# A change to a kernel

A Trainium2 kernel in raw Bass. Each change is traced through the code before it is run; then its result is given, and at the end why.

## The inputs

The reference program's inputs, by name, type and shape:

~~~text
L0_attn_x: float32 [4, 1024, 128]
L0_attn_wq: float32 [128, 128]
L0_attn_wk: float32 [128, 128]
L0_attn_wv: float32 [128, 128]
L0_attn_wo: float32 [128, 128]
L0_attn_bo: float32 [128]
L0_attn_cw1: float32 [16, 32, 1]
L0_attn_cb1: float32 [16, 32]
L0_attn_cw2: float32 [16, 32, 32]
L0_attn_cb2: float32 [16, 32]
L0_attn_cw3: float32 [16, 1, 32]
L0_attn_cb3: float32 [16, 1]
L0_ffn_router_w: float32 [8, 128]
L0_ffn_w1: float32 [8, 128, 512]
L0_ffn_b1: float32 [8, 512]
L0_ffn_w2: float32 [8, 512, 128]
L0_ffn_b2: float32 [8, 128]
L1_attn_Wqkv: float32 [384, 128]
L1_attn_Wout: float32 [128, 128]
L1_attn_alpha: float32 [16, 4]
L1_attn_beta: float32 [16, 4]
L1_ffn_Wqkv: float32 [6, 128, 3072]
L1_ffn_q_scale: float32 [6, 64]
L1_ffn_k_scale: float32 [6, 64]
L1_ffn_Wo: float32 [6, 1024, 128]
L1_ffn_ln_g: float32 [6, 128]
L1_ffn_ln_b: float32 [6, 128]
L1_ffn_W1: float32 [6, 128, 682]
L1_ffn_b1: float32 [6, 682]
L1_ffn_W2: float32 [6, 341, 128]
L1_ffn_b2: float32 [6, 128]
~~~

## The kernel

This version passes the check below. Parts that the changes do not touch are left out, as marked.

~~~python
from contextlib import ExitStack, contextmanager
import numpy as np
import concourse.bass as bass
from concourse import mybir
F32 = mybir.dt.float32
BF16 = mybir.dt.bfloat16
I32 = mybir.dt.int32
ALU = mybir.AluOpType
ACT = mybir.ActivationFunctionType
AX = mybir.AxisListType
P = 128
D = 128
BATCH = 4
SEQ = 1024
NT = BATCH * SEQ // P
TB = SEQ // P
@contextmanager
def stage_semaphores(nc, prefix):
    taken = []
    def sem(name):
        taken.append(nc.alloc_semaphore(name=f"{prefix}_{name}"))
        return taken[-1]
# ... lines 23 to 25 left out
def layernorm_rows(nc, name, src, dst, const, residual=False, first=None, last=None):
    with ExitStack() as ctx:
        sem = ctx.enter_context(stage_semaphores(nc, name))
# ... lines 29 to 76 left out
def local_attention_stage(nc, y_all, const, dram):
    H, DH, WIN = 16, 8, 7
    PAD = WIN // 2
    WH = WIN * H
    with ExitStack() as ctx:
        def sb(name, shape, dt=F32):
            return ctx.enter_context(nc.sbuf_tensor("a_" + name, shape, dt))
        sem = ctx.enter_context(stage_semaphores(nc, "a"))
        ident = const["ident"]
# ... lines 86 to 94 left out
        kt = sb("kt", [P, SEQ + 2 * PAD])
# ... lines 96 to 123 left out
        xin_ready, xt_turned, xt_ready, q_done, qkv_ready, prod_ready, prod_used, sc_done = (
            sem(s) for s in ("xin_ready", "xt_turned", "xt_ready", "q_done", "qkv_ready", "prod_ready", "prod_used", "sc_done"))
        sc_ready, sub_ready, exp_ready, fw_ready, fw_turned, fwt_ready, spread_done, out_done, stored = (
            sem(s) for s in ("sc_ready", "sub_ready", "exp_ready", "fw_ready", "fw_turned", "fwt_ready", "spread_done", "out_done", "stored"))
        conn_dram = nc.dram_tensor("a_conn_scratch", (WIN, H), F32, kind="Internal").ap()
        with nc.Block() as block:
# ... lines 130 to 147 left out
            def _(eng):
                eng.wait_ge(w_in, 16 * W_DMAS)
                with eng.Fori(0, BATCH) as b:
# ... lines 151 to 159 left out
                    for w in range(WIN):
                        eng.wait_ge(prod_ready, b * 2 * WIN + w + 1)
                        for t in range(TB):
                            mm = eng.matmul(pa[:, t // 4, (t % 4) * WH + w * H:(t % 4) * WH + (w + 1) * H],
                                            prod[w % 2][:, t * P:(t + 1) * P], head_sum[:, :], start=True, stop=True,
                                            skip_group_check=True)
# ... lines 166 to 172 left out
                    for w in range(WIN + 1):
# ... lines 174 to 180 left out
                        if w >= 1:
                            eng.wait_ge(prod_ready, b * 2 * WIN + WIN + w)
                            for t in range(TB):
                                mm = eng.matmul(pd[:, t // 4, (t % 4) * P:(t % 4 + 1) * P], prod[w % 2][:, t * P:(t + 1) * P],
                                                wo[:, :], start=(w == 1 and t % 4 == 0), stop=(w == WIN),
                                                skip_group_check=True)
                            mm.then_inc(prod_used, 1)
                    eng.sem_inc(out_done, 1)
            @block.scalar
            def _(eng):
# ... lines 191 to 196 left out
                with eng.Fori(0, BATCH) as b:
                    eng.wait_ge(xt_turned, b + 1)
                    eng.activation(xt[:, :], pa[:].rearrange("p a b -> p (a b)"), ACT.Copy).then_inc(xt_ready, 1)
                    for k, (dst, ps) in enumerate(((qt[:, :], pb), (kt[:, PAD:PAD + SEQ], pc), (vt[:, PAD:PAD + SEQ], pd))):
                        eng.wait_ge(q_done, 3 * b + k + 1)
                        eng.activation(dst, ps[:].rearrange("p a b -> p (a b)"), ACT.Copy,
                                       scale=(float(1.0 / np.float32(np.sqrt(DH))) if k == 0 else 1.0)).then_inc(qkv_ready, 1)
# ... lines 204 to 208 left out
                    eng.activation(sc[:], sc[:], ACT.Exp).then_inc(exp_ready, 1)
                    eng.wait_ge(fw_turned, b + 1)
                    eng.activation(fwt[:, :], pb[0:WH].rearrange("p a b -> p (a b)"), ACT.Copy).then_inc(fwt_ready, 1)
            @block.vector
            def _(eng):
# ... lines 214 to 225 left out
                eng.tensor_tensor(h2[:], h2[:], cb2[:, :].unsqueeze(1).broadcast_to((H, WIN, 32)), ALU.add).then_inc(h_ready, 1)
# ... lines 227 to 241 left out
                eng.tensor_scalar(conn[:, :], conn[:, :], crec[:, 0:1], None, ALU.mult).then_inc(conn_ready, 1)
# ... lines 243 to 247 left out
                with eng.Fori(0, BATCH) as b:
                    rows = y_all[:, bass.ds(b * TB, TB), :]
                    eng.tensor_copy(xin[:], rows).then_inc(xin_ready, 1)
                    for w in range(WIN):
# ... lines 252 to 255 left out
                        eng.tensor_tensor(prod[w % 2][:, :], qt[:, :], kt[:, w:w + SEQ], ALU.mult).then_inc(prod_ready, 1)
# ... lines 257 to 260 left out
                    eng.tensor_tensor(sc[:], sc[:], smax[:].unsqueeze(2).broadcast_to((P, TB, WIN, H)), ALU.subtract).then_inc(sub_ready, 1)
                    eng.wait_ge(exp_ready, b + 1)
# ... lines 263 to 272 left out
                    eng.tensor_tensor(fw[:], fw[:], rec[:].unsqueeze(2).broadcast_to((P, TB, WIN, H)), ALU.mult).then_inc(fw_ready, 1)
                    for w in range(WIN):
# ... lines 275 to 279 left out
                        eng.tensor_tensor(prod[(w + 1) % 2][:, :], (pa, pc)[w % 2][:].rearrange("p a b -> p (a b)"),
                                          vt[:, w:w + SEQ], ALU.mult).then_inc(prod_ready, 1)
# ... lines 282 to 285 left out
def experts_stage(nc, y_all, const, dram):
# ... lines 287 to 289 left out
    with ExitStack() as ctx:
        def sb(name, shape, dt=F32):
            return ctx.enter_context(nc.sbuf_tensor("b_" + name, shape, dt))
        sem = ctx.enter_context(stage_semaphores(nc, "b"))
        ident = const["ident"]
        router = sb("router", [P, E])
        ones = sb("ones", [P, P])
        before = sb("before", [P, P])
# ... lines 298 to 323 left out
        py = [ctx.enter_context(nc.psum_tensor(f"b_py{k}", [P, 4, D], F32)) for k in range(2)]
        pm = [ctx.enter_context(nc.psum_tensor(f"b_pm{k}", [P, 512], F32)) for k in range(2)]
        c_in, ones_ready, xin_ready, turned, xt_ready, routed, logit_ready = (
            sem(s) for s in ("c_in", "ones_ready", "xin_ready", "turned", "xt_ready", "routed", "logit_ready"))
        sub_ready, exp_ready, count_ready, total_ready, eq_ready, rank_ready, ranks_read = (
            sem(s) for s in ("sub_ready", "exp_ready", "count_ready", "total_ready", "eq_ready", "rank_ready", "ranks_read"))
        w_in = [sem("w_in0"), sem("w_in1")]
        expert_used, h_done, gelu_done, y_done, part_done = (
            sem(s) for s in ("expert_used", "h_done", "gelu_done", "y_done", "part_done"))
# ... lines 333 to 337 left out
        with nc.Block() as block:
            @block.sync
            def _(eng):
                eng.dma_start(router[:, :], dram["b_router"]).then_inc(c_in, 16)
                eng.dma_start(before[:, :], dram["b_before"]).then_inc(c_in, 16)
                def step(b, e, m, u, n):
# ... lines 344 to 348 left out
                    eng.dma_start(b2[u][:, :], dram["L0_ffn_b2"][one].broadcast_to((P, D))).then_inc(w_in[u], 16)
# ... lines 350 to 359 left out
            def _(eng):
                eng.wait_ge(c_in, 32)
                with eng.Fori(0, NT // 2) as pair:
                    for u in range(2):
                        n = pair * 2 + u
                        eng.wait_ge(xin_ready, n + 1)
                        eng.wait_ge(xt_ready, pair * 2)
                        eng.transpose(pm[u][:, 0:P], xin[u][:, :], ident[:, :]).then_inc(turned, 1)
                eng.wait_ge(xt_ready, NT)
                for n in range(NT):
                    mm = eng.matmul(ph[0][:, n * E:(n + 1) * E], xt[:, n * P:(n + 1) * P], router[:, :], start=True, stop=True,
                                    skip_group_check=True)
# ... lines 372 to 381 left out
                eng.matmul(ph[2][:, 0:NT * E], ones[:, :], flat, start=True, stop=True).then_inc(rank_ready, 1)
# ... lines 383 to 400 left out
            def _(eng):
                with eng.Fori(0, NT // 2) as pair:
                    for u in range(2):
                        n = pair * 2 + u
                        eng.wait_ge(turned, n + 1)
                        eng.activation(xt[:, bass.ds(n * P, P)], pm[u][:, 0:P], ACT.Copy).then_inc(xt_ready, 1)
                eng.wait_ge(routed, 1)
                eng.activation(score[:].rearrange("p b e t -> p b t e"), ph[0][:, 0:NT * E].rearrange("p (b t e) -> p b t e", b=BATCH, t=TB),
                               ACT.Copy).then_inc(logit_ready, 1)
                eng.wait_ge(sub_ready, 1)
                eng.activation(score[:], score[:], ACT.Exp).then_inc(exp_ready, 1)
# ... lines 412 to 420 left out
            def _(eng):
                with eng.Fori(0, NT // 2) as pair:
                    for u in range(2):
                        n = pair * 2 + u
                        eng.wait_ge(turned, pair * 2)
# ... lines 426 to 432 left out
                eng.wait_ge(exp_ready, 1)
# ... lines 434 to 444 left out
                with eng.Fori(0, 30) as k:
# ... lines 446 to 449 left out
                    eng.tensor_reduce(count[:, :], above[:], AX.X, ALU.add).then_inc(count_ready, 1)
# ... lines 451 to 460 left out
                eng.tensor_reduce(count[:, :], above[:], AX.X, ALU.add).then_inc(count_ready, 1)
# ... lines 462 to 482 left out
                def step(b, e, m, u, n):
                    eng.wait_ge(w_in[u], (n + 1) * (16 * W_DMAS))
                    for half in range(2):
                        tiles = slice(4 * half, 4 * half + 4)
                        eng.wait_ge(y_done, m * 2 + half + 1)
                        eng.tensor_tensor(part[:, tiles, :], py[half][:], b2[u][:, :].unsqueeze(1).broadcast_to((P, 4, D)), ALU.add).then_inc(part_done, 1)
# ... lines 489 to 495 left out
                    eng.sem_inc(expert_used, 1)
                pairs(eng, step)
def fourier_attention_stage(nc, y_all, const, dram):
    H, DH = 16, 8
# ... lines 500 to 504 left out
    with ExitStack() as ctx:
        def sb(name, shape, dt=F32):
            return ctx.enter_context(nc.sbuf_tensor("c_" + name, shape, dt))
        sem = ctx.enter_context(stage_semaphores(nc, "c"))
        ident = const["ident"]
# ... lines 510 to 533 left out
        on = sb("on", [P, TB, D])
# ... lines 535 to 551 left out
        c_in, zeroed, f_done, f_ready, parts_ready, out_dram_done, placed = (
            sem(s) for s in ("c_in", "zeroed", "f_done", "f_ready", "parts_ready", "out_dram_done", "placed"))
        xin_ready, turned, xt_ready, qkv_done, qkv_ready, hi_ready = (
            sem(s) for s in ("xin_ready", "turned", "xt_ready", "qkv_done", "qkv_ready", "hi_ready"))
        s1_ready, mx_done, negm_ready, m_turned, m_ready, m_out, m_in = (
            sem(s) for s in ("s1_ready", "mx_done", "negm_ready", "m_turned", "m_ready", "m_out", "m_in"))
        vg_ready, s2_ready, exp_done, pv_done, o_read, o_turned, on_ready = (
            sem(s) for s in ("vg_ready", "s2_ready", "exp_done", "pv_done", "o_read", "o_turned", "on_ready"))
        on_turned, ont_ready, out_done, batch_done = (
            sem(s) for s in ("on_turned", "ont_ready", "out_done", "batch_done"))
# ... lines 562 to 568 left out
        with nc.Block() as block:
            @block.sync
            def _(eng):
# ... lines 572 to 574 left out
                for r in range(PARTS):
                    eng.dma_start(qp[ROWS + 8 * r:ROWS + 8 * r + 8, :, :],
                                  dram["c_query_basis"][Q_PART[r]].unsqueeze(1).broadcast_to((8, H, SEQ))).then_inc(c_in, 16)
# ... lines 578 to 581 left out
                for r in range(PARTS):
                    eng.dma_start(kp[ROWS + 8 * r:ROWS + 8 * r + 8, :, :],
                                  k_dram[K_PART[r]].rearrange("(h d) t -> d h t", d=DH)).then_inc(placed, 16)
                eng.wait_ge(placed, 16 * PARTS)
                with eng.Fori(0, BATCH) as b:
# ... lines 587 to 591 left out
                    for r in range(PARTS):
                        eng.dma_start(qp[8 * r:8 * r + 8, :, :], q_dram[Q_PART[r]].rearrange("(h d) t -> d h t", d=DH)).then_inc(placed, 16)
                        eng.dma_start(kp[8 * r:8 * r + 8, :, :], k_dram[K_PART[r]].rearrange("(h d) t -> d h t", d=DH)).then_inc(placed, 16)
# ... lines 595 to 603 left out
            def _(eng):
                eng.memset(vg[:], 0.0)
                eng.memset(ve[:], 1.0)
                eng.drain().then_inc(zeroed, 1)
            @block.tensor
            def _(eng):
# ... lines 610 to 614 left out
                with eng.Fori(0, BATCH) as b:
# ... lines 616 to 630 left out
                    def body(g, G, maxima):
                        live = g is not None
                        for c in range(max(N1 if maxima else 0, N2 + LAG if live else 0)):
                            if maxima and c < N1:
# ... lines 635 to 641 left out
                                eng.matmul(ps[:, bank, 0:nk], qp[0:FEAT, bass.ds(head, 1), qt * P:(qt + 1) * P].rearrange("p a q -> p (a q)"),
                                           kp[0:FEAT, bass.ds(head, 1), k0:k0 + nk].rearrange("p a q -> p (a q)"),
                                           start=not diag, stop=True, skip_group_check=True).then_inc(s1_ready, 1)
# ... lines 645 to 671 left out
                        if live:
                            for blk in range(2):
# ... lines 674 to 678 left out
                                mm.then_inc(o_turned, 1)
                        if maxima:
# ... lines 681 to 683 left out
                            eng.transpose(ps[0:GROUP * TB, MB, 0:P], negm[:, :], ident[:, :]).then_inc(m_turned, 1)
# ... lines 685 to 698 left out
            def _(eng):
                eng.wait_ge(f_done, 1)
                eng.activation(kf[:, :], flat(ps[:, 0:2, :]), ACT.Copy).then_inc(f_ready, 1)
                eng.drain()
                eng.activation(kparts[:, 0, :], kf[:, :], ACT.Copy).then_inc(hi_ready, 1)
                eng.wait_ge(zeroed, 1)
                with eng.Fori(0, BATCH) as b:
                    eng.wait_ge(turned, b + 1)
                    eng.activation(xt[:, :], flat(ps[:, 0:2, :]), ACT.Copy).then_inc(xt_ready, 1)
                    for k, (dst, parts) in enumerate(((qf, qparts), (kf, kparts))):
# ... lines 709 to 712 left out
                        eng.activation(dst[:, :], flat(ps[:, 2 + 2 * k:4 + 2 * k, :]), ACT.Copy,
                                       scale=(float(DH) ** -0.5 if k == 0 else 1.0)).then_inc(qkv_ready, 1)
                        eng.drain()
                        eng.activation(parts[:, 0, :], dst[:, :], ACT.Copy).then_inc(hi_ready, 1)
# ... lines 717 to 721 left out
                    def body(g, G, maxima):
                        if g is not None:
                            eng.wait_ge(pv_done, G * N2)
                            eng.activation(vg[:, :, :, 0:DH + 1].rearrange("p t h d -> p t h d"),
                                           ve[:, :, bass.ds(g * GROUP, GROUP), :], ACT.Copy).then_inc(vg_ready, 1)
# ... lines 727 to 734 left out
                    eng.activation(ont[:, :], flat(ps[:, 0:2, :]), ACT.Copy).then_inc(ont_ready, 1)
            @block.vector
            def _(eng):
# ... lines 738 to 745 left out
                eng.sem_inc(parts_ready, 1)
                with eng.Fori(0, BATCH) as b:
# ... lines 748 to 751 left out
                    eng.sem_inc(parts_ready, 1)
                    def body(g, G, maxima):
                        live = g is not None
                        for c in range(max(N1 if maxima else 0, N2 + LAG if live else 0)):
                            if maxima and c < N1:
                                hh, (qt, k0, nk, diag) = c // len(S1), S1[c % len(S1)]
                                eng.wait_ge(s1_ready, (G + 1) * N1 + c + 1)
                                eng.tensor_reduce(mx[:, hh, qt, k0 // 512:k0 // 512 + 1], ps[:, S1B[c % 2], 0:nk], AX.X, ALU.max).then_inc(mx_done, 1)
# ... lines 760 to 763 left out
                        if live:
                            for blk in range(2):
                                eng.wait_ge(o_turned, 2 * G + blk + 1)
# ... lines 767 to 772 left out
                        if maxima:
# ... lines 774 to 777 left out
                            eng.tensor_scalar(negm[:, :].rearrange("p (h t) -> p h t", t=TB), mx[:, :, :, 0], -1.0, None, ALU.mult).then_inc(negm_ready, 1)
# ... lines 779 to 791 left out
def local_transformer_stage(nc, xw, const, dram):
    LAYERS, HEADS, DH, WIN = 6, 16, 64, 32
    INNER = HEADS * DH
# ... lines 795 to 797 left out
    with ExitStack() as ctx:
        def sb(name, shape, dt=F32):
            return ctx.enter_context(nc.sbuf_tensor("d_" + name, shape, dt))
        sem = ctx.enter_context(stage_semaphores(nc, "d"))
        ident, neg_half = const["ident"], const["neg_half"]
# ... lines 803 to 809 left out
        qk_scale_rows = sb("qk_scale_rows", [P, 2, 2, DH])
        rot_base = sb("rot_base", [P, 2, 2, TB, DH])
        rot = sb("rot", [P, 2, 2, TB, DH])
# ... lines 813 to 819 left out
        qk_raw = sb("qk_raw", [P, 2, HEADS, DH])
        qk_sq = sb("qk_sq", [P, 2, HEADS, DH])
        qk_part = [sb(f"qk_part{p}", [P, 2, HEADS, DH]) for p in range(2)]
        qk_swap = sb("qk_swap", [P, 2, HEADS, DH])
        sq_sum = sb("sq_sum", [P, 2 * HEADS])
# ... lines 825 to 842 stand in the diff
        last_a = sb("last_a", [P, 1])
        last_f = sb("last_f", [P, 1])
        stats = sb("stats", [P, 6])
        mv = sb("mv", [P, 2])
        var_eps = sb("var_eps", [P, 1])
# ... lines 848 to 852 left out
        lin = sb("lin", [P, FF])
        hid = sb("hid", [P, FF])
        hid_t = sb("hid_t", [P, 3, P])
        ysum = sb("ysum", [P, D])
# ... lines 857 to 862 stand in the diff
        begun, xn0, lnv0, lnr0 = sem("begun"), sem("xn0"), sem("lnv0"), sem("lnr0")
        xin_ready, tx_ready, xs_ready = sem("xin_ready"), sem("tx_ready"), sem("xs_ready")
        qk_ready, v_ready, t_ready, sq_ready = sem("qk_ready"), sem("v_ready"), sem("t_ready"), sem("sq_ready")
# ... lines 866 to 873 stand in the diff
        hid_ready, f5_ready, hidt_ready, w2_ready, y_done = (
            sem("hid_ready"), sem("f5_ready"), sem("hidt_ready"), sem("w2_ready"), sem("y_done"))
        layer_end = {e: sem("end_" + e) for e in ("pe", "act", "dve", "pool", "sp")}
        def end_layer(eng, who, ended):
            eng.drain()
            eng.sem_inc(layer_end[who], 1)
            eng.wait_ge(tab_in, 64)
# ... lines 881 to 896 stand in the diff
        with nc.Block() as block:
            @block.sync
            def _(eng):
                for dst, src in ((rot_base, "rot_base"), (mask, "d_mask"), (ident_b, "ident_b"), (keep, "d_keep")):
                    eng.dma_start(dst[:], dram[src]).then_inc(tab_in, 16)
                def load_qkv(layer):
                    eng.dma_start(wqkv[:, :], dram["L1_ffn_Wqkv"][bass.ds(layer - 1, 1)].rearrange("l d n -> (l d) n")).then_inc(wqkv_in, 16)
                def load_others(layer):
                    one = bass.ds(layer - 1, 1)
                    eng.dma_start(qk_scale_rows[:].rearrange("p a b d -> p (a b d)"),
                                  dram["d_qk_scale"][one].broadcast_to((P, 4 * DH))).then_inc(scale_in, 16)
                    eng.dma_start(wo[:, :, :], dram["L1_ffn_Wo"][one].rearrange("l (c p) n -> p (l c) n", p=P)).then_inc(w_in, 16)
                    eng.dma_start(w1[:, :], dram["L1_ffn_W1"][one].rearrange("l d n -> (l d) n")).then_inc(w_in, 16)
                    eng.dma_start(w2[:, 0:2, :], dram["L1_ffn_W2"][one, 0:256].rearrange("l (c p) n -> p (l c) n", p=P)).then_inc(w_in, 16)
                    eng.dma_start(w2[0:FF - 256, 2, :], dram["L1_ffn_W2"][one, 256:FF].rearrange("l p n -> (l p) n")).then_inc(w_in, 16)
                    eng.dma_start(b1_rows[:, :], dram["L1_ffn_b1"][one].broadcast_to((P, 2 * FF))).then_inc(w_in, 16)
# ... lines 913 to 925 stand in the diff
                def slot(l, i, n, p, live):
                    a, s, f, g = live(0), live(1), live(2), live(3)
                    def qk(c):
                        if c == 0:
                            eng.wait_ge(xs_ready, n + 1)
                            if s:
                                eng.wait_ge(qk_evac, 4 * n)
                            if f:
                                eng.wait_ge(v_evac, 2 * (n - 1))
                        elif c == 1 and f:
                            eng.wait_ge(t_evac, 4 * (n - 1))
                        elif c == 3:
                            eng.wait_ge(qk_evac, 4 * n + 1)
                        eng.matmul(ring[c % 3][:, :], xs_a[p][:, :], wqkv[:, c * 512:(c + 1) * 512],
                                   start=True, stop=True).then_inc(qk_ready, 1)
                    def turn(c):
                        if c == 0:
# ... lines 943 to 945 left out
                            elif f:
                                eng.wait_ge(t_evac, 4 * (n - 1))
                                eng.wait_ge(v_evac, 2 * (n - 1))
# ... lines 949 to 962 left out
                    def score_pair(j):
                        if j == 0:
# ... lines 965 to 968 left out
                            for odd in range(2):
                                eng.matmul(sp[:, odd, :, :], ident_b[:, :],
                                           mask[:, bass.ds((i + TB - 1) % TB, 1), :].broadcast_to((P, 8, 2 * WIN)),
                                           start=True, stop=False, skip_group_check=True)
                        for odd in range(2):
                            r = 64 * odd
                            for w in range(4):
                                mm = eng.matmul(sp[32 * w:32 * w + 32, odd, j, :], qt[r:r + 64, j, 32 * w:32 * w + 32],
                                                kt[1 - p][r:r + 64, j, 32 * w:32 * w + 64],
                                                start=False, stop=True, skip_group_check=True, tile_position=(r, 32 * w))
# ... lines 979 to 982 left out
                    if first(i):
                        eng.wait_ge(wqkv_in, 16 * (l + 1))
                        eng.wait_ge(tab_in, 64)
                        eng.wait_ge(xin_ready, n + 1)
                        eng.transpose(small[:, TX, :], xin[0][:, :], ident[:, :]).then_inc(tx_ready, 1)
# ... lines 988 to 1001 stand in the diff
                        eng.wait_ge(x1_ready, n - 2)
                        eng.transpose(small[:, F13, :], x1[:, :], ident[:, :]).then_inc(f1_ready, 1)
                    if a:
                        qk(3)
# ... lines 1006 to 1009 left out
                    if g:
                        eng.wait_ge(xsf_ready, n - 2)
                        eng.transpose(small[:, F2Y, :], xs_f[:, :], ident[:, :]).then_inc(f2_ready, 1)
# ... lines 1013 to 1015 left out
                    if g:
                        eng.wait_ge(xnf_ready, n - 2)
                        eng.transpose(small[:, F13, :], xnf[:, :], ident[:, :]).then_inc(f3_ready, 1)
                    if s:
                        values(1)
                    if a and live(-1):
# ... lines 1022 to 1024 left out
                        eng.transpose(small[:, TX, :], xin[1 - p][:, :], ident[:, :]).then_inc(tx_ready, 1)
# ... lines 1026 to 1038 left out
                    if g:
                        eng.wait_ge(hid_ready, n - 2)
                        for c, (lo, w) in enumerate(FFC):
                            mm = eng.transpose(op[0:w, c, :], hid[:, lo:lo + w], ident[:, :])
# ... lines 1043 to 1046 left out
                    if g:
                        eng.wait_ge(hidt_ready, n - 2)
                        if a and live(-1):
                            eng.wait_ge(xs_ready, n + 2)
                        for c, (lo, w) in enumerate(FFC):
# ... lines 1052 to 1068 stand in the diff
            def _(eng):
# ... lines 1070 to 1083 stand in the diff
                        eng.wait_ge(t_ready, 4 * (n - 1) + c + 1)
                        half = c // 2
                        src = ring[(c + 1) % 3][:, :].rearrange("p (j t) -> p j t", t=P)
# ... lines 1087 to 1092 stand in the diff
                            eng.wait_ge(ss_ready, n)
                        for c in range(4):
                            eng.wait_ge(qk_ready, 4 * n + c + 1)
                            eng.activation(qk_raw[:, c // 2, 8 * (c % 2):8 * (c % 2) + 8, :].rearrange("p h d -> p (h d)"),
# ... lines 1097 to 1102 stand in the diff
                        eng.drain()
                        eng.activation(kt[p][:, :, 0:WIN], kt[1 - p][:, :, P:P + WIN], ACT.Copy,
                                       scale=keep[:, bass.ds((i + TB - 1) % TB, 1)]).then_inc(kcarry, 1)
                    if s:
                        for c in range(2):
# ... lines 1108 to 1127 stand in the diff
                        w = FFC[2][1]
                        eng.activation(hid_t[0:w, 2, :], op[0:w, 2, :], ACT.Copy)
                        eng.drain().then_inc(hidt_ready, 1)
# ... lines 1131 to 1145 stand in the diff
                    eng.tensor_copy(dst[64:128, 0:1], last[64:128, :])
                    eng.drain()
                    eng.tensor_scalar(last[64:128, :], src[64:128, P - 1:P], keep[64:128, bass.ds(i % TB, 1)], None, ALU.mult)
                    eng.drain().then_inc(done, 1)
                def slot(l, i, n, p, live):
                    a, s, f, g = live(0), live(1), live(2), live(3)
# ... lines 1152 to 1154 left out
                    if first(i):
                        eng.wait_ge(scale_in, 16 * (l + 1))
                        eng.wait_ge(tab_in, 64)
                        eng.wait_ge(zeroed, 1)
                        for which in range(2):
                            for cs in range(2):
                                eng.tensor_tensor(rot[:, which, cs, :, :], rot_base[:, which, cs, :, :],
                                                  qk_scale_rows[:, which, cs:cs + 1, :].broadcast_to((P, TB, DH)), ALU.mult)
                        eng.drain().then_inc(tables, 1)
# ... lines 1164 to 1179 stand in the diff
                            eng.wait_ge(t_ready, 4 * (n - 1))
                        eng.tensor_tensor(part[:, 0], qk_raw[:, 0],
                                          rot[:, 0, 0, bass.ds(i % TB, 1), :].broadcast_to((P, HEADS, DH)), ALU.mult)
# ... lines 1183 to 1195 stand in the diff
                        eng.drain()
                        eng.bn_aggr(mv[:, :], stats[:, :])
                        eng.drain()
                        eng.tensor_scalar(var_eps[:, :], mv[:, 1:2], 1e-5, None, ALU.add).then_inc(var_ready, 1)
                        eng.wait_ge(rstd_ready, n - 2)
                        eng.tensor_scalar(xnf[:, :], small[:, F2Y, :], mv[:, 0:1], rstd[:, 0:1], ALU.subtract, ALU.mult).then_inc(xnf_ready, 1)
                    if g:
                        eng.wait_ge(f3_ready, n - 2)
                        eng.tensor_scalar(xnf_t[:, :], small[:, F13, :], ln_gb[:, 0:1], ln_gb[:, 1:2], ALU.mult, ALU.add).then_inc(xnft_ready, 1)
                    if a:
                        eng.wait_ge(qk_evac, 4 * n + 4)
                        eng.tensor_tensor(part[:, 1], qk_raw[:, 1],
                                          rot[:, 1, 0, bass.ds(i % TB, 1), :].broadcast_to((P, HEADS, DH)), ALU.mult)
                    if g:
                        eng.wait_ge(w1_ready, n - 2)
                        eng.tensor_tensor(gate_in[:, :], op[:, 4:8, :].rearrange("p c t -> p (c t)")[:, 0:FF], b1_rows[:, FF:], ALU.add)
                        eng.tensor_tensor(lin[:, :], op[:, 0:4, :].rearrange("p c t -> p (c t)")[:, 0:FF], b1_rows[:, 0:FF], ALU.add)
                        eng.drain().then_inc(gate_ready, 1)
                    if a and live(-1):
# ... lines 1215 to 1218 left out
                    if g:
                        eng.wait_ge(gelu_ready, n - 2)
                        eng.tensor_tensor(hid[:, :], lin[:, :], gate[:, :], ALU.mult).then_inc(hid_ready, 1)
# ... lines 1222 to 1226 left out
                    if g:
                        eng.wait_ge(w2_ready, n - 2)
                        eng.tensor_tensor(ysum[:, :], small[:, F2Y, :], b2_rows[:, :], ALU.add)
                        eng.drain()
                        eng.tensor_tensor(xw[:, bass.ds(i - 3, 1), :].rearrange("p a d -> p (a d)"), ysum[:, :], x1[:, :], ALU.add).then_inc(y_done, 1)
                    if s:
                        eng.wait_ge(s_ready, n)
                        eng.tensor_reduce(smax[:], sp[:].rearrange("p o j k -> p (o j) k"), AX.X, ALU.max)
                        eng.drain()
                        eng.tensor_tensor(probs[:], sp[:].rearrange("p o j k -> p (o j) k"), smax[:, :].unsqueeze(2).broadcast_to((P, HEADS, 2 * WIN)),
                                          ALU.subtract).then_inc(sub_ready, 1)
                    if a:
                        eng.wait_ge(swap_ready, n + 1)
                        flat = part[:].rearrange("p a h d -> p (a h d)")
                        eng.tensor_tensor(flat, flat, qk_swap[:].rearrange("p a h d -> p (a h d)"), ALU.add)
                        eng.drain()
                    if a:
                        eng.wait_ge(rn_ready, n + 1)
                        heads = part[:].rearrange("p a h d -> p (a h) d")
                        eng.tensor_tensor(heads, heads, rnorm[:, :].unsqueeze(2).broadcast_to((P, 2 * HEADS, DH)),
                                          ALU.mult).then_inc(rope_ready, 1)
# ... lines 1248 to 1254 stand in the diff
                def slot(l, i, n, p, live):
                    a, s, f, g = live(0), live(1), live(2), live(3)
                    def squares(which):
                        raw = qk_raw[:, which].rearrange("p h d -> p (h d)")
                        return eng.tensor_tensor(qk_sq[:, which].rearrange("p h d -> p (h d)"), raw, raw, ALU.mult)
# ... lines 1260 to 1271 stand in the diff
                            eng.wait_ge(ss_ready, n)
                        squares(0)
                    if g:
                        eng.wait_ge(var_ready, n - 2)
                        eng.tensor_tensor(rstd[:, :], var_eps[:, :], neg_half[:, 0:1], ALU.pow).then_inc(rstd_ready, 1)
                    if a and live(-1):
                        eng.wait_ge(tx_ready, n + 1)
                        row = xw[:, bass.ds(i + 1, 1), :].rearrange("p a d -> p (a d)")
                        eng.tensor_tensor(xin[1 - p][:, :], row, ones[:, :], ALU.mult).then_inc(xin_ready, 1)
                    if a:
                        eng.wait_ge(qk_evac, 4 * n + 4)
                        squares(1).then_inc(sq_ready, 1)
                        if s:
                            eng.wait_ge(rope_ready, n)
                        hd = DH // 2
                        for which in range(2):
                            for out, src in ((0, hd), (hd, 0)):
                                eng.tensor_tensor(qk_swap[:, which, :, out:out + hd], qk_raw[:, which, :, src:src + hd],
                                                  rot[:, which, 1, bass.ds(i % TB, 1), out:out + hd].broadcast_to((P, HEADS, hd)),
                                                  ALU.mult)
                        eng.drain().then_inc(swap_ready, 1)
                    if a:
                        eng.wait_ge(ss_ready, n + 1)
                        eng.tensor_tensor(rnorm[:, :], sq_clip[:, :], neg_half[:, 0:2 * HEADS], ALU.pow).then_inc(rn_ready, 1)
                slots(eng, "pool", slot)
STAGES = (local_attention_stage, experts_stage, fourier_attention_stage, local_transformer_stage,)
def build(nc, dram, out):
    with ExitStack() as ctx:
        def sb(name, shape, dt=F32):
            return ctx.enter_context(nc.sbuf_tensor(name, shape, dt))
        x_all = sb("x_all", [P, NT, D])
        y_all = sb("y_all", [P, NT, D])
        const = {"ident": sb("ident", [P, P]), "neg_half": sb("neg_half", [P, 64])}
        made = ctx.enter_context(nc.semaphore("made"))
        with nc.Block() as block:
            @block.sync
            def _(eng):
                eng.dma_start(const["ident"][:, :], dram["ident"]).then_inc(made, 16)
# ... lines 1310 to 1403 left out
~~~

## The check

Each version is built for the chip and then run in the instruction-level simulator with its race detector on. The run must end, and the outputs must be finite and agree with the reference within bounds. A version can fail by a data race, a semaphore race, a deadlock, NaN or inf, wrong values, a read of memory that it has not written, or a refusal by the build. The simulator fills memory that was never written with NaN and refuses most reads of bytes that still belong to an earlier tile. The race detector takes semaphore waits and drains, with what follows from them, as order. Queue order serves between TensorE's matmuls and transposes, except in the row-tile case below; on another engine it does not order a compute instruction's write after an earlier compute instruction's read, whatever the distance. It also counts as data races, when nothing orders them, two engines on one PSUM bank and 32-partition quadrant, reads included; two matmuls from different row tiles of one tiling mode into one bank and quadrant; and two Pool instructions in which different Q7 cores both read or both write the same 16 partitions, the cores being counted from each operand's start partition. A wait on an engine's compute instruction covers its earlier compute instructions. Most reads of SBUF or PSUM bytes last written under another tensor's name are refused, padding included.

## Change 1, to the kernel above

~~~diff
--- before.py
+++ after.py
@@ -825,18 +825,16 @@
         sq_clip = sb("sq_clip", [P, 2 * HEADS])
         rnorm = sb("rnorm", [P, 2 * HEADS])
         v_sb = [sb(f"v{p}", [P, INNER]) for p in range(2)]
-        v_prev = sb("v_prev", [P, INNER])
+        v_up = [sb(f"v_up{p}", [P, INNER]) for p in range(2)]
         qt = sb("qt", [P, 8, P])
         kt = [sb(f"kt{p}", [P, 8, WIN + P]) for p in range(2)]
         smax = sb("smax", [P, HEADS])
         probs = sb("probs", [P, HEADS, 2 * WIN])
         psum_row = sb("psum_row", [P, HEADS])
         prec = sb("prec", [P, HEADS])
-        probs_n = sb("probs_n", [P, HEADS, 2 * WIN])
         own_t = sb("own_t", [P, HEADS, WIN])
         prev_t = sb("prev_t", [P, HEADS, WIN])
-        band = sb("band", [P, HEADS, P])
-        band_prev = sb("band_prev", [P, HEADS, WIN])
+        o_rows = sb("o_rows", [P, HEADS, DH])
         ot = sb("ot", [P, 8, P])
         x1 = sb("x1", [P, D])
         xs_f = sb("xs_f", [P, P])
@@ -857,6 +855,7 @@
         ring = [ctx.enter_context(nc.psum_tensor(f"d_ring{k}", [P, 512], F32)) for k in range(3)]
         sp = ctx.enter_context(nc.psum_tensor("d_sp", [P, 2, 8, 2 * WIN], F32))
         op = ctx.enter_context(nc.psum_tensor("d_op", [P, 8, P], F32))
+        op_heads = op[:].rearrange("p c (u d) -> p (c u) d", d=DH)
         small = ctx.enter_context(nc.psum_tensor("d_small", [P, 4, P], F32))
         TX, F13, F2Y, WO = range(4)
         wqkv_in, scale_in, w_in, tab_in, tables, zeroed = sem("wqkv_in"), sem("scale_in"), sem("w_in"), sem("tab_in"), sem("tables"), sem("zeroed")
@@ -866,8 +865,8 @@
         qk_evac, v_evac, t_evac, blocks_ready = sem("qk_evac"), sem("v_evac"), sem("t_evac"), sem("blocks_ready")
         ss_ready, rn_ready, swap_ready, rope_ready = sem("ss_ready"), sem("rn_ready"), sem("swap_ready"), sem("rope_ready")
         kcarry, s_ready, sub_ready, exp_ready = sem("kcarry"), sem("s_ready"), sem("sub_ready"), sem("exp_ready")
-        rec_ready, pn_ready, band_ready = sem("rec_ready"), sem("pn_ready"), sem("band_ready")
-        pv_ready, ot_ready, wo_ready, vprev_ready = sem("pv_ready"), sem("ot_ready"), sem("wo_ready"), sem("vprev_ready")
+        v_up_ready, o_rows_ready, o_turned, pv_begun = sem("v_up_ready"), sem("o_rows_ready"), sem("o_turned"), sem("pv_begun")
+        pv_ready, ot_ready, wo_ready = sem("pv_ready"), sem("ot_ready"), sem("wo_ready")
         x1_ready, f1_ready, xsf_ready, f2_ready = sem("x1_ready"), sem("f1_ready"), sem("xsf_ready"), sem("f2_ready")
         var_ready, rstd_ready, xnf_ready, f3_ready = sem("var_ready"), sem("rstd_ready"), sem("xnf_ready"), sem("f3_ready")
         xnft_ready, w1_ready, gate_ready, gelu_ready = sem("xnft_ready"), sem("w1_ready"), sem("gate_ready"), sem("gelu_ready")
@@ -881,16 +880,18 @@
             for other, s in layer_end.items():
                 if other != who:
                     eng.wait_ge(s, ended)
+        def layer_slots(eng, who, slot, l):
+            for i in range(4):
+                slot(l, i, l * NT + i, i % 2, lambda lag, i=i: 0 <= i - lag < NT)
+            with eng.Fori(2, NT // 2 - 1) as pair:
+                for u in range(2):
+                    i = pair * 2 + u
+                    slot(l, i, l * NT + i, u, lambda lag: True)
+            for i in range(NT - 2, NT + 3):
+                slot(l, i, l * NT + i, i % 2, lambda lag, i=i: 0 <= i - lag < NT)
         def slots(eng, who, slot):
             with eng.Fori(0, LAYERS) as l:
-                for i in range(4):
-                    slot(l, i, l * NT + i, i % 2, lambda lag, i=i: 0 <= i - lag < NT)
-                with eng.Fori(2, NT // 2 - 1) as pair:
-                    for u in range(2):
-                        i = pair * 2 + u
-                        slot(l, i, l * NT + i, u, lambda lag: True)
-                for i in range(NT - 2, NT + 3):
-                    slot(l, i, l * NT + i, i % 2, lambda lag, i=i: 0 <= i - lag < NT)
+                layer_slots(eng, who, slot, l)
                 end_layer(eng, who, l + 1)
         def first(i):
             return isinstance(i, int) and i == 0
@@ -913,13 +914,22 @@
                     eng.dma_start(b2_rows[:, :], dram["L1_ffn_b2"][one].broadcast_to((P, D))).then_inc(w_in, 16)
                     eng.dma_start(ln_gb[:, :], dram["d_ln_gb"][one].rearrange("l p c -> (l p) c")).then_inc(w_in, 16)
                 load_qkv(1)
+                eng.wait_ge(zeroed, 1)
+                def slot(l, i, n, p, live):
+                    if first(i):
+                        load_others(l + 1)
+                    if live(1):
+                        eng.wait_ge(v_evac, 2 * n)
+                        eng.dma_start(v_up[1 - p][WIN:P, :], v_sb[1 - p][0:P - WIN, :]).then_inc(v_up_ready, 16)
+                        eng.dma_start(v_up[1 - p][0:WIN, :], v_sb[p][P - WIN:P, :]).then_inc(v_up_ready, 16)
                 with eng.Fori(1, LAYERS) as layer:
-                    load_others(layer)
+                    layer_slots(eng, "sp", slot, layer - 1)
                     eng.wait_ge(v_ready, 2 * NT * layer)
                     load_qkv(layer + 1)
                     end_layer(eng, "sp", layer)
-                load_others(LAYERS)
+                layer_slots(eng, "sp", slot, LAYERS - 1)
                 end_layer(eng, "sp", LAYERS)
+                eng.wait_ge(v_up_ready, 32 * LAYERS * NT)
             W_DMAS = 7
             @block.tensor
             def _(eng):
@@ -988,14 +998,19 @@
                     if a:
                         qk(0)
                     if g:
+                        eng.wait_ge(o_rows_ready, n - 2)
+                        for c in range(INNER // P):
+                            mm = eng.transpose(op[:, c, :], o_rows[:, 2 * c:2 * c + 2, :].rearrange("p h d -> p (h d)"), ident[:, :])
+                        mm.then_inc(o_turned, 1)
+                    if a:
+                        qk(1)
+                    if g:
                         eng.wait_ge(ot_ready, n - 2)
                         if live(4):
                             eng.wait_ge(y_done, n - 3)
                         for c in range(INNER // P):
                             mm = eng.matmul(small[:, WO, :], ot[:, c, :], wo[:, c, :], start=(c == 0), stop=(c == 7))
                         mm.then_inc(wo_ready, 1)
-                    if a:
-                        qk(1)
                     if a:
                         qk(2)
                     if g:
@@ -1052,17 +1067,17 @@
                             mm = eng.matmul(small[:, F2Y, :], hid_t[0:w, c, :], w2[0:w, c, :], start=(c == 0), stop=(c == 2))
                         mm.then_inc(w2_ready, 1)
                     if f:
-                        eng.wait_ge(band_ready, n - 1)
-                        if g:
-                            eng.wait_ge(vprev_ready, n - 2)
+                        eng.wait_ge(blocks_ready, n - 1)
+                        eng.wait_ge(v_up_ready, 32 * (n - 1))
+                        eng.sem_inc(pv_begun, 1)
                         for h in range(HEADS):
-                            r = 64 * (h % 2)
                             at = 8 * (h % 2) + h // 2
-                            eng.matmul(op[r:r + 64, h // 2, :], v_sb[p][:, h * DH:(h + 1) * DH], band[:, at, :],
-                                       start=True, stop=False, skip_group_check=True, tile_position=(0, r))
-                            mm = eng.matmul(op[r:r + 64, h // 2, 0:WIN], v_prev[96:128, h * DH:(h + 1) * DH],
-                                            band_prev[96:128, at, :],
-                                            start=False, stop=True, skip_group_check=True, tile_position=(96, r))
+                            for k, (blocks, v) in enumerate(((own_t, v_sb[p]), (prev_t, v_up[p]))):
+                                for w in range(4):
+                                    r = slice(32 * w, 32 * w + 32)
+                                    mm = eng.matmul(op_heads[r, h, :], blocks[r, at, :], v[r, h * DH:(h + 1) * DH],
+                                                    start=(k == 0 and h % 8 == 0), stop=(k == 1), skip_group_check=True,
+                                                    tile_position=(32 * w, 32 * w))
                         mm.then_inc(pv_ready, 1)
                 slots(eng, "pe", slot)
             @block.scalar
@@ -1070,14 +1085,6 @@
                 eng.wait_ge(tab_in, 64)
                 def slot(l, i, n, p, live):
                     a, s, f, g = live(0), live(1), live(2), live(3)
-                    def band_windows(lo, hi):
-                        for w in range(lo, hi):
-                            r = slice(32 * w, 32 * w + 32)
-                            eng.activation(band[r, :, r], own_t[r, :, :], ACT.Copy)
-                            if w:
-                                eng.activation(band[32 * w - 32:32 * w, :, r], prev_t[r, :, :], ACT.Copy)
-                            else:
-                                eng.activation(band_prev[96:128, :, :], prev_t[0:32, :, :], ACT.Copy)
                     def evac_turned(c):
                         if c == 0 and f:
                             eng.wait_ge(s_ready, n - 1)
@@ -1087,6 +1094,11 @@
                         dst = (qt[:, 4 * half:4 * half + 4, :] if c % 2 == 0
                                else kt[1 - p][:, 4 * half:4 * half + 4, WIN:])
                         eng.activation(dst, src, ACT.Copy).then_inc(t_evac, 1)
+                    def evac_attended():
+                        eng.wait_ge(o_turned, n - 2)
+                        eng.activation(ot[:], op[:], ACT.Copy).then_inc(ot_ready, 1)
+                    if g and not a:
+                        evac_attended()
                     if a:
                         if s:
                             eng.wait_ge(swap_ready, n)
@@ -1097,6 +1109,8 @@
                                            ring[c % 3][:, :], ACT.Copy).then_inc(qk_evac, 1)
                             if c == 0 and g:
                                 eng.activation(table_probe[:, 0:1], neg_half[:, 0:1], ACT.Gelu)
+                            if c == 1 and g:
+                                evac_attended()
                     if s:
                         for c in range(4):
                             evac_turned(c)
@@ -1108,20 +1122,12 @@
                             eng.wait_ge(v_ready, 2 * (n - 1) + c + 1)
                             if c == 0 and g:
                                 eng.wait_ge(pv_ready, n - 2)
-                                eng.wait_ge(vprev_ready, n - 2)
+                                eng.wait_ge(v_up_ready, 32 * (n - 1))
                             eng.activation(v_sb[1 - p][:, c * 512:(c + 1) * 512], ring[(2 + c) % 3][:, :],
                                            ACT.Copy).then_inc(v_evac, 1)
-                    if f:
-                        eng.wait_ge(blocks_ready, n - 1)
-                        if g:
-                            eng.wait_ge(pv_ready, n - 2)
-                        band_windows(0, 3)
                     if g:
                         eng.wait_ge(gate_ready, n - 2)
                         eng.activation(gate[:], gate_in[:], ACT.Gelu).then_inc(gelu_ready, 1)
-                    if f:
-                        band_windows(3, 4)
-                        eng.drain().then_inc(band_ready, 1)
                     if g:
                         eng.wait_ge(f5_ready, n - 2)
                         eng.activation(hid_t[:, 0:2, :], op[:, 0:2, :], ACT.Copy)
@@ -1131,15 +1137,10 @@
                     if s:
                         eng.wait_ge(sub_ready, n)
                         eng.activation(probs[:], probs[:], ACT.Exp, scale=8.0).then_inc(exp_ready, 1)
-                    if f:
-                        eng.wait_ge(pv_ready, n - 1)
-                        if g:
-                            eng.wait_ge(wo_ready, n - 2)
-                        eng.activation(ot[:], op[:], ACT.Copy).then_inc(ot_ready, 1)
-                        eng.activation(v_prev[96:128, :], v_sb[p][96:128, :], ACT.Copy).then_inc(vprev_ready, 1)
                 slots(eng, "act", slot)
             @block.vector
             def _(eng):
+                prec_by_head = prec[:, :].rearrange("p (u c) -> p c u", u=2).unsqueeze(3)
                 def shifted(dst, last, src, i, done):
                     eng.tensor_copy(dst[0:64, :], src[0:64, :])
                     eng.tensor_copy(dst[64:128, 1:P], src[64:128, 0:P - 1])
@@ -1164,16 +1165,22 @@
                         eng.wait_ge(tx_ready, n + 1)
                         shifted(xs_a[0], last_a, small[:, TX, :], i, xs_ready)
                     if g:
+                        eng.wait_ge(pv_ready, n - 2)
+                        eng.tensor_tensor(o_rows[:].rearrange("p (c u) d -> p c u d", u=2), op[:].rearrange("p c (u d) -> p c u d", d=DH),
+                                          prec_by_head.broadcast_to((P, HEADS // 2, 2, DH)), ALU.mult).then_inc(o_rows_ready, 1)
+                    if f:
+                        eng.wait_ge(exp_ready, n - 1)
+                        eng.tensor_reduce(psum_row[:], probs[:], AX.X, ALU.add)
+                        if g:
+                            eng.wait_ge(pv_ready, n - 2)
+                        eng.transpose(own_t[:], probs[:, :, WIN:2 * WIN])
+                        eng.transpose(prev_t[:], probs[:, :, 0:WIN])
+                        eng.drain().then_inc(blocks_ready, 1)
+                        eng.reciprocal(prec[:], psum_row[:])
+                    if g:
                         eng.wait_ge(wo_ready, n - 2)
                         eng.tensor_tensor(x1[:, :], xw[:, bass.ds(i - 3, 1), :].rearrange("p a d -> p (a d)"), small[:, WO, :],
                                           ALU.add).then_inc(x1_ready, 1)
-                    if f:
-                        eng.wait_ge(exp_ready, n - 1)
-                        eng.tensor_reduce(psum_row[:], probs[:], AX.X, ALU.add)
-                        eng.drain()
-                        if g:
-                            eng.wait_ge(pn_ready, n - 2)
-                        eng.reciprocal(prec[:], psum_row[:]).then_inc(rec_ready, 1)
                     if a:
                         eng.wait_ge(qk_evac, 4 * n + 2)
                         if f:
@@ -1183,13 +1190,6 @@
                     if g:
                         eng.wait_ge(f1_ready, n - 2)
                         shifted(xs_f, last_f, small[:, F13, :], i + TB - 3, xsf_ready)
-                    if f:
-                        eng.wait_ge(pn_ready, n - 1)
-                        if g:
-                            eng.wait_ge(band_ready, n - 2)
-                        eng.transpose(own_t[:], probs_n[:, :, WIN:2 * WIN])
-                        eng.transpose(prev_t[:], probs_n[:, :, 0:WIN])
-                        eng.drain().then_inc(blocks_ready, 1)
                     if g:
                         eng.wait_ge(f2_ready, n - 2)
                         eng.bn_stats(stats[:, :], small[:, F2Y, :])
@@ -1248,7 +1248,7 @@
                 slots(eng, "dve", slot)
             @block.gpsimd
             def _(eng):
-                for z in (band[:], band_prev[:], v_prev[:, :], kt[0][:], kt[1][:], last_a[:, :], last_f[:, :]):
+                for z in (v_sb[1][:, :], kt[0][:], kt[1][:], last_a[:, :], last_f[:, :]):
                     eng.memset(z, 0.0)
                 eng.memset(ones[:, :], 1.0)
                 eng.drain().then_inc(zeroed, 1)
@@ -1260,12 +1260,6 @@
                     if first(i):
                         eng.tensor_copy(xin[0][:, :], xw[:, 0, :]).then_inc(xin_ready, 1)
                         eng.wait_ge(tables, l + 1)
-                    if f:
-                        eng.wait_ge(rec_ready, n - 1)
-                        if g:
-                            eng.wait_ge(blocks_ready, n - 2)
-                        eng.tensor_tensor(probs_n[:], probs[:], prec[:, :].unsqueeze(2).broadcast_to((P, HEADS, 2 * WIN)),
-                                          ALU.mult).then_inc(pn_ready, 1)
                     if a:
                         eng.wait_ge(qk_evac, 4 * n + 2)
                         if s:
~~~

### Trace

1. The hunks, in order.
 - Buffers: `v_prev`, `probs_n`, `band`, `band_prev` go; `v_up[0..1]` [128,1024] and `o_rows` [128,16,64] come. `op_heads` is a view of `op`.
 - Semaphores: `v_up_ready`, `o_rows_ready`, `o_turned`, `pv_begun` replace `rec_ready`, `pn_ready`, `band_ready`, `vprev_ready`.
 - `layer_slots` is split out, and SP now runs slots with two DMAs each into `v_up`.
 - PE: transposes of `o_rows` into `op`, `qk(1)` moved, PV rewritten as 32x32 tiles at (32w, 32w).
 - ACT: band copies removed, `evac_attended` added, the guard on `v_sb` changed.
 - DVE: normalisation into `o_rows`; the reduce, transposes and reciprocal moved up.
 - Pool: memset list changed, `probs_n` product removed.

2. Space. Per partition `v_prev` 4 KiB, `probs_n` 4 KiB, `band` 8 KiB and `band_prev` 2 KiB go (18 KiB). `v_up` 8 KiB and `o_rows` 4 KiB come (12 KiB). Use shrinks.

3. Are the PV values right? `at = 8*(h%2)+h//2`. `own_t[r, at, :]` holds keys on partitions and queries on the free axis, so the matmul gives [query, d] in quadrant w. `v_up` holds V shifted down 32 rows, which pairs with `probs[:, :, 0:WIN]`, the scores against `kt` columns 32w to 32w+31. The view `prec` "p (u c) -> p c u" gives index 8u+c for head 2c+u, the same `at`. The shapes [128,8,2,64] agree.

4. Accumulation flags. Heads 0 to 7 fill bank 0 of `op` (8 x 64 fp32 = 2 KiB), heads 8 to 15 bank 1. `start` is set at h=0 and h=8 for each w, clearing that bank in quadrant w. Later heads at k=0 find clear bits and overwrite, and k=1 adds. The Trainium skill's PSUM page gives this bank x quadrant rule. Row tile w writes only quadrant w, so two row tiles never meet in one quadrant.

5. `op` between engines. PV end gives `pv_ready`; DVE waits `n - 2` and reads `op`; PE waits `o_rows_ready` and transposes into `op`; ACT waits `o_turned` and copies to `ot`; PE waits `ot_ready` before WO, and the W1 matmuls, whose result DVE reads at `w1_ready`, follow. Before the next PV, PE has waited `hidt_ready`. The chain is closed.

6. Same-engine DVE hazards. `o_rows` reads `prec`, then `reciprocal` writes it in the same slot. `eng.drain().then_inc(blocks_ready, 1)` stands between. The reduce's `psum_row` is drained before the reciprocal too. `own_t` and `prev_t` are rewritten after `pv_ready` n-2. Closed.

7. Deadlock? In slot 3, ACT copies qk chunks 0 and 1, then waits `o_turned` 1. PE issues `qk(0)`, then waits `o_rows_ready` 1, which DVE gives after `pv_ready` 1 from slot 2. PE transposes, issues `qk(1)`, then waits `ot_ready`. ACT's chunk 1 needs `qk_ready` 14, issued before that wait. No cycle appears. `pv_begun` is never awaited in the printed lines.

8. First contents of `v_up`. Layer 0, slot 1: n=1, p=1. SP waits `v_evac` 2 and starts `v_up[0][32:128] <- v_sb[0][0:96]` and `v_up[0][0:32] <- v_sb[1][96:128]`. `v_sb[1]` was zeroed by Pool, and SP waited `zeroed`. The source is initialised.

9. When is `v_sb[1]` next written? ACT slot 2: n=2, p=0, `s` true, destination `v_sb[1 - p]` = `v_sb[1]`. Its guard is:
 `if c == 0 and g:` / `eng.wait_ge(pv_ready, n - 2)` / `eng.wait_ge(v_up_ready, 32 * (n - 1))`.
 `g = live(3)` is `0 <= 2 - 3`, false. Neither wait is issued. Only `v_ready` 2*(n-1)+c+1 = 3 and 4 is awaited.

10. Does something else put the slot-1 DMA's read of `v_sb[1][96:128]` before this write? `v_up_ready` is new, so its waits all stand in the diff: PE in `if f`, ACT under `g`, SP after the last layer. PE slot 1 has f = `0 <= 1 - 2`, false. PE slot 2 waits `v_up_ready` 32 only in its last block, after `values(1)` for tile 1 has been issued. ACT's write needs just those `values`. So the chain to the ACT write passes no DMA completion. SP itself signals nothing between its slots. The DMA page of the Trainium skill says only the completion semaphore shows that a DMA has landed. The write after read is unordered.

11. Test a steady slot: n=5, p=1. ACT writes `v_sb[0]` (tile 4) over tile 2. DMAs for tiles 2 and 3 read tile 2; `v_up_ready` 32*4 = 128 covers tiles 0 to 3. `pv_ready` 3 covers PV of tile 2, which reads `v_sb[0]` and `v_up[0]`. With `g` true this is closed. In slot 3 the wait is 64, also sufficient. The gap is slot 2 only, and it recurs in each layer, where the slot-1 DMA reads the previous layer's tile 31 from `v_sb[1]`.

12. Semaphore counting in the same place. Since ACT in slot 2 does not wait for slot 1's DMAs, SP passes `v_evac` 4 and issues two more, all incrementing `v_up_ready`. PE's wait for 32 in slot 2 can then be met partly by the later pair. That is a semaphore race, but it comes after the ACT write in program flow. In later slots the `g` wait keeps the next pair back.

13. Layer end. PE's f in slot NT+1 waits for 32*(l+1)*NT, all DMAs of the layer, before its `layer_end`. That boundary is closed.

14. Weighing. Arithmetic, PSUM and deadlock checks close. The forecast is an unordered pair: SP's DMA reading `v_sb[1][96:128]` in slot 1 and ACT's write of `v_sb[1]` in slot 2, present on every schedule as a missing order. The counting fault on `v_up_ready` is met just after, so a data race is expected first.

Verdict before the run: it fails with a data race (chance of passing: 5 in 100).

### Result

The version failed with a data race.

~~~text
RaceCondition: Single-core race (core 0)
WRITE(d_v1) without proper synchronization with prior op READ(d_v1) that updates d_v_up_ready to 32, but this WRITE only waited on d_v_up_ready >= 0 since its last clear or decrement (4 increments before that are not counted). The prior op is SDMA packets on HWDGE queue of SP (qSPDynamicHW) engines 0,1,2,3,4,5,6,7,8,9,10,11,12,13,14,15 (#271 on engine 0).
Prior Instruction I-5242 :  SP DMACopy out=[dt.float32@d_v_up0_set:[[1024, 32], [1, 1024]]] in=[dt.float32@d_v1_set+98304:[[1024, 32], [1, 1024]]] queue=qSPDynamicHW mode=Copy oob_is_err=True cce_op=AluOpType.bypass single_packet=False ant_dge_precooked=False  update:S[d_v_up_ready]+=16
Current Instruction I-7900 : ACT Activation wait:S[d_v_ready]>=R[Activation_tmp_7897] out=[dt.float32@d_v1_set:[[1024, 128], [1, 512]]] in=[dt.float32@d_ring2_set:[[512, 128], [1, 512]], 0, 1, 0] func=ActivationFunctionType.Copy  update:S[d_v_evac]++1
~~~

## Trying a fix

Steps 9 and 10 found it: I-5242 is the slot-1 DMA reading `v_sb[1][96:128]` (offset 98304 = 96 * 1024), I-7900 the ACT write in slot 2. The `>= 0` is the missing wait. ACT must wait whenever `f` holds, before `v_evac` releases more DMAs.

~~~diff
--- before.py
+++ after.py
@@ -1123,4 +1123,5 @@
                             if c == 0 and g:
                                 eng.wait_ge(pv_ready, n - 2)
+                            if c == 0 and f:
                                 eng.wait_ge(v_up_ready, 32 * (n - 1))
                             eng.activation(v_sb[1 - p][:, c * 512:(c + 1) * 512], ring[(2 + c) % 3][:, :],
~~~

In slot 2 of layer 0 ACT now waits for 32, both slot-1 DMAs; later layers add 32 * NT each. Those DMAs need only `v_evac` from ACT's slot 1, so no cycle arises. Slot 2's DMAs now start after that wait, which also orders the count PE reads and closes step 12. No memory is added. The remaining risk is a fault hidden behind this one, perhaps in left-out lines; the printed chains on `op`, `prec` and `v_up` look closed. Chance of passing: 86 in 100.

The patched version passed the check.

The pass confirms that the read of `v_sb[1]` and its overwrite are now ordered in the simulator; the patched version was not run on a chip. The patch cures the fault. It gives up, in slot 2 of each layer, the overlap of ACT's write with slot 1's two DMAs.

## Why change 1 failed

The deciding rule is that a compute write over bytes that a DMA reads must be ordered after that DMA's completion, and the Trainium skill's DMA page states that only the full completion count shows that a DMA has landed. The order is therefore missing on a chip too. No run shows whether the outputs would change: these 32 rows meet `prev_t` of a layer's first tile, which the mask likely zeroes, and the mask's contents are not printed.

Before the change, `v_sb[1]` had no reader within a layer ahead of slot 2's write.

The trace in hindsight. Step 9 decided it, with step 10 ruling out an indirect order.

Step 12's second fault recounts correctly. In the failing version four DMAs, adding 64 in all, can be in flight when PE waits for 32. The patched version lacks it: ACT waits for 32 before it raises `v_evac` to 4, which SP's next pair needs. The result names only the data race, so no run showed that second fault.

Step 5 leaned partly on PE lines left out. The patched version, which keeps those lines, supports the closures of steps 5, 7 and 13 in the simulator.

To carry over. When a pipelined kernel gains a reader of a double-buffered tile, a DMA or another engine, check that every overwrite is ordered after it, the first slots of the pipeline included, where a guard such as `g` is still false although the new reader already runs.
